# Ordering of the row-maximum reductions and the shift computation on the Vector engine in the cross-attention stage

A Trainium2 kernel in raw Bass, reviewed for correctness before it was run.

## The reference

~~~python
import numpy as np
import jax
import jax.numpy as jnp
def _softmax(x, axis=-1):
    return jax.nn.softmax(x, axis=axis)
def _gelu(x):
    return jax.nn.gelu(x, approximate=True)
def _silu(x):
    return jax.nn.silu(x)
def _sigmoid(x):
    return jax.nn.sigmoid(x)
def _layernorm(x, axis=-1, eps=1e-05):
    m = jnp.mean(x, axis=axis, keepdims=True)
    v = jnp.var(x, axis=axis, keepdims=True)
    return (x - m) / jnp.sqrt(v + eps)
def _scatter_add(tgt, idx, src, axis=0):
    return tgt.at[idx].add(src)
def _segment_sum(src, seg, n):
    return jax.ops.segment_sum(src, seg, n)
kernel_name = 'mk_decoder_postln_d1_seqx_r4_013bb0'
def setup_inputs(seed: int=0):
    np.random.seed(seed)
    _w = jnp.asarray
    def _rec_inputs():
        import jax
        import jax.numpy as jnp
        _rk = jax.random.key(seed)
        x = -0.0002928 + 1 * jax.random.normal(jax.random.fold_in(_rk, 1), (4, 1024, 256), jnp.float32)
        _lenS = 1024 - jax.random.randint(jax.random.fold_in(_rk, 7), (4,), 0, max(1, 1024 // 4) + 1, jnp.int32)
        _lenS2 = 77 - jax.random.randint(jax.random.fold_in(_rk, 8), (4,), 0, max(1, 77 // 4) + 1, jnp.int32)
        _ctx_1024P = jax.random.normal(jax.random.fold_in(_rk, 11), (4, 16, 256), jnp.float32)
        _ctx_1024c = jax.random.dirichlet(jax.random.fold_in(_rk, 511), 0.3 * jnp.ones((16,), jnp.float32), (4, 77))
        _ctx_1024t = jnp.einsum('bsk,bkd->bsd', _ctx_1024c, _ctx_1024P)
        _ctx_1024t = _ctx_1024t * jax.lax.rsqrt(jnp.mean(jnp.square(_ctx_1024t)) + 1e-12) * 0.953939
        ctx_1024 = -1.39393e-06 + 0.999914 * (_ctx_1024t + 0.3 * jax.random.normal(jax.random.fold_in(_rk, 611), (4, 77, 256), jnp.float32))
        _validS = jnp.arange(1024)[None, :] < _lenS[:, None]
        _validS2 = jnp.arange(77)[None, :] < _lenS2[:, None]
        _causal = jnp.tril(jnp.ones((1024, 1024), dtype=bool))
        mask_Bx1x1xS2_ik0 = jnp.where(jnp.broadcast_to(_validS2[:, None, None, :], (4, 1, 1, 77)), 0, 1).astype(jnp.int32)
        return (x, ctx_1024, mask_Bx1x1xS2_ik0)
    x, ctx_1024, mask_Bx1x1xS2_ik0 = _rec_inputs()
    def _L0_attn_setup():
        import jax, jax.numpy as jnp
        import numpy as np
        import math
        DIM = 256
        NUM_HEADS = 16
        HEAD_DIM = DIM // NUM_HEADS
        MAX_BIAS = 8.0
        SCALE = HEAD_DIM ** (-0.5)
        def _alibi_slopes(n):
            def pow2(n):
                start = 2.0 ** (-2.0 ** (-(math.log2(n) - 3)))
                return [start * start ** i for i in range(n)]
            if math.log2(n).is_integer():
                return pow2(n)
            c = 2 ** math.floor(math.log2(n))
            return pow2(c) + _alibi_slopes(2 * c)[0::2][:n - c]
        def _rotate_half(t):
            t1, t2 = jnp.split(t, 2, axis=-1)
            return jnp.concatenate([-t2, t1], axis=-1)
        key = jax.random.key(seed)
        k1, k2, k3, k4 = jax.random.split(key, 4)
        B, N, C = (2, 512, DIM)
        x = jax.random.normal(k1, (B, N, C), dtype=jnp.float32)
        qkv_w = jax.random.normal(k2, (3 * C, C), dtype=jnp.float32) * C ** (-0.5)
        proj_w = jax.random.normal(k3, (C, C), dtype=jnp.float32) * C ** (-0.5)
        proj_b = jax.random.normal(k4, (C,), dtype=jnp.float32) * 0.01
        slopes = jnp.asarray(np.array(_alibi_slopes(NUM_HEADS), dtype=np.float32))
        return {'x': x, 'qkv_w': qkv_w, 'proj_w': proj_w, 'proj_b': proj_b, 'slopes': slopes}
    _L0_attn_all = _L0_attn_setup()
    _L0_attn_in = {k: v for k, v in _L0_attn_all.items() if k in ('qkv_w', 'proj_w', 'proj_b', 'slopes')}
    del _L0_attn_all
    def _L0_xattn_setup():
        import jax, jax.numpy as jnp
        import numpy as np
        HEADS = 16
        D_MODEL = 256
        HEAD_DIM = D_MODEL // HEADS
        NEG = -1000000000000000.0
        def _split_heads(x):
            B, L, _ = x.shape
            return x.reshape(B, L, HEADS, HEAD_DIM).transpose(0, 2, 1, 3)
        key = jax.random.key(seed)
        ks = jax.random.split(key, 13)
        B, L = (2, 512)
        scale = 1.0 / np.sqrt(D_MODEL)
        inp = {'q': jax.random.normal(ks[0], (B, L, D_MODEL), jnp.float32), 'k': jax.random.normal(ks[1], (B, L, D_MODEL), jnp.float32), 'v': jax.random.normal(ks[2], (B, L, D_MODEL), jnp.float32), 'mask': jax.random.randint(ks[3], (B, 1, 1, L), 0, 2, jnp.int32), 'Wq': jax.random.normal(ks[4], (D_MODEL, D_MODEL), jnp.float32) * scale, 'bq': jax.random.normal(ks[5], (D_MODEL,), jnp.float32) * scale, 'Wk': jax.random.normal(ks[6], (D_MODEL, D_MODEL), jnp.float32) * scale, 'bk': jax.random.normal(ks[7], (D_MODEL,), jnp.float32) * scale, 'Wv': jax.random.normal(ks[8], (D_MODEL, D_MODEL), jnp.float32) * scale, 'bv': jax.random.normal(ks[9], (D_MODEL,), jnp.float32) * scale, 'Wo': jax.random.normal(ks[10], (D_MODEL, D_MODEL), jnp.float32) * scale, 'bo': jax.random.normal(ks[11], (D_MODEL,), jnp.float32) * scale}
        return inp
    _L0_xattn_all = _L0_xattn_setup()
    _L0_xattn_in = {k: v for k, v in _L0_xattn_all.items() if k in ('Wq', 'bq', 'Wk', 'bk', 'Wv', 'bv', 'Wo', 'bo')}
    del _L0_xattn_all
    def _L0_ffn_setup():
        import jax, jax.numpy as jnp
        import numpy as np
        B, T, C, E, K, CAP, H = (8, 512, 256, 8, 2, 1024, 1024)
        key = jax.random.key(seed)
        ks = jax.random.split(key, 6)
        s = 0.02
        return {'x': jax.random.normal(ks[0], (B, T, C), jnp.float32), 'rw1': s * jax.random.normal(ks[1], (C, H), jnp.float32), 'rb1': jnp.zeros((H,), jnp.float32), 'rw2': s * jax.random.normal(ks[2], (H, E), jnp.float32), 'rb2': jnp.zeros((E,), jnp.float32), 'ew1': s * jax.random.normal(ks[3], (E, C, H), jnp.float32), 'eb1': jnp.zeros((E, H), jnp.float32), 'ew2': s * jax.random.normal(ks[4], (E, H, C), jnp.float32), 'eb2': jnp.zeros((E, C), jnp.float32)}
    _L0_ffn_all = _L0_ffn_setup()
    _L0_ffn_in = {k: v for k, v in _L0_ffn_all.items() if k in ('rw1', 'rb1', 'rw2', 'rb2', 'ew1', 'eb1', 'ew2', 'eb2')}
    del _L0_ffn_all
    return {'x': x, 'ctx_1024': ctx_1024, 'mask_Bx1x1xS2_ik0': mask_Bx1x1xS2_ik0, 'L0_attn_qkv_w': _L0_attn_in['qkv_w'], 'L0_attn_proj_w': _L0_attn_in['proj_w'], 'L0_attn_proj_b': _L0_attn_in['proj_b'], 'L0_attn_slopes': _L0_attn_in['slopes'], 'L0_xattn_Wq': _L0_xattn_in['Wq'], 'L0_xattn_bq': _L0_xattn_in['bq'], 'L0_xattn_Wk': _L0_xattn_in['Wk'], 'L0_xattn_bk': _L0_xattn_in['bk'], 'L0_xattn_Wv': _L0_xattn_in['Wv'], 'L0_xattn_bv': _L0_xattn_in['bv'], 'L0_xattn_Wo': _L0_xattn_in['Wo'], 'L0_xattn_bo': _L0_xattn_in['bo'], 'L0_ffn_rw1': _L0_ffn_in['rw1'], 'L0_ffn_rb1': _L0_ffn_in['rb1'], 'L0_ffn_rw2': _L0_ffn_in['rw2'], 'L0_ffn_rb2': _L0_ffn_in['rb2'], 'L0_ffn_ew1': _L0_ffn_in['ew1'], 'L0_ffn_eb1': _L0_ffn_in['eb1'], 'L0_ffn_ew2': _L0_ffn_in['ew2'], 'L0_ffn_eb2': _L0_ffn_in['eb2']}
def reference(x, ctx_1024, mask_Bx1x1xS2_ik0, L0_attn_qkv_w, L0_attn_proj_w, L0_attn_proj_b, L0_attn_slopes, L0_xattn_Wq, L0_xattn_bq, L0_xattn_Wk, L0_xattn_bk, L0_xattn_Wv, L0_xattn_bv, L0_xattn_Wo, L0_xattn_bo, L0_ffn_rw1, L0_ffn_rb1, L0_ffn_rw2, L0_ffn_rb2, L0_ffn_ew1, L0_ffn_eb1, L0_ffn_ew2, L0_ffn_eb2):
    import jax
    import jax.numpy as jnp
    def _L0_attn_ref(x, qkv_w, proj_w, proj_b, slopes):
        import jax, jax.numpy as jnp
        import numpy as np
        import math
        DIM = 256
        NUM_HEADS = 16
        HEAD_DIM = DIM // NUM_HEADS
        MAX_BIAS = 8.0
        SCALE = HEAD_DIM ** (-0.5)
        def _alibi_slopes(n):
            def pow2(n):
                start = 2.0 ** (-2.0 ** (-(math.log2(n) - 3)))
                return [start * start ** i for i in range(n)]
            if math.log2(n).is_integer():
                return pow2(n)
            c = 2 ** math.floor(math.log2(n))
            return pow2(c) + _alibi_slopes(2 * c)[0::2][:n - c]
        def _rotate_half(t):
            t1, t2 = jnp.split(t, 2, axis=-1)
            return jnp.concatenate([-t2, t1], axis=-1)
        B, N, C = x.shape
        H, D = (NUM_HEADS, HEAD_DIM)
        qkv = (x @ qkv_w.T).reshape(B, N, 3, H, D).transpose(2, 0, 3, 1, 4)
        q, k, v = (qkv[0], qkv[1], qkv[2])
        inv_freq = 1.0 / 10000.0 ** (jnp.arange(0, D, 2, dtype=jnp.float32) / D)
        freqs = jnp.arange(N, dtype=jnp.float32)[:, None] * inv_freq[None, :]
        sin = jnp.tile(jnp.sin(freqs), (1, 2))
        cos = jnp.tile(jnp.cos(freqs), (1, 2))
        q = q * cos + _rotate_half(q) * sin
        k = k * cos + _rotate_half(k) * sin
        attn = jnp.einsum('bhqd,bhkd->bhqk', q, k) * SCALE
        pos = jnp.arange(N, dtype=jnp.float32)
        diff = pos[None, :] - pos[:, None]
        diff = jnp.where(diff > 0, 0.0, diff)
        alibi = diff[None, :, :] * slopes[:, None, None] * MAX_BIAS
        attn = attn + alibi[None]
        w = jax.nn.softmax(attn, axis=-1)
        out = jnp.einsum('bhqk,bhkd->bhqd', w, v)
        out = out.transpose(0, 2, 1, 3).reshape(B, N, C)
        return out @ proj_w.T + proj_b
    def _L0_xattn_ref(q, k, v, mask, Wq, bq, Wk, bk, Wv, bv, Wo, bo):
        import jax, jax.numpy as jnp
        import numpy as np
        HEADS = 16
        D_MODEL = 256
        HEAD_DIM = D_MODEL // HEADS
        NEG = -1000000000000000.0
        def _split_heads(x):
            B, L, _ = x.shape
            return x.reshape(B, L, HEADS, HEAD_DIM).transpose(0, 2, 1, 3)
        B, L, _ = q.shape
        qh = _split_heads(q @ Wq.T + bq)
        kh = _split_heads(k @ Wk.T + bk)
        vh = _split_heads(v @ Wv.T + bv)
        scores = jnp.einsum('bhqd,bhkd->bhqk', qh, kh) / jnp.sqrt(jnp.float32(HEAD_DIM))
        scores = scores + mask.astype(scores.dtype) * NEG
        weights = jax.nn.softmax(scores, axis=-1)
        attn = jnp.einsum('bhqk,bhkd->bhqd', weights, vh)
        attn = attn.transpose(0, 2, 1, 3).reshape(B, L, D_MODEL)
        return attn @ Wo.T + bo
    def _L0_ffn_ref(x, rw1, rb1, rw2, rb2, ew1, eb1, ew2, eb2):
        import jax, jax.numpy as jnp
        import numpy as np
        B, T, C, E, K, CAP, H = (8, 512, 256, 8, 2, 1024, 1024)
        Bx, Tx, Cx = x.shape
        N = Bx * Tx
        logits = jax.nn.relu(x @ rw1 + rb1) @ rw2 + rb2
        vals, ids = jax.lax.top_k(logits, K)
        probs = jax.nn.softmax(vals, axis=-1)
        ids_f = ids.reshape(N * K)
        probs_f = probs.reshape(N * K)
        xr = jnp.repeat(x.reshape(N, Cx), K, axis=0)
        m = jax.nn.one_hot(ids_f, E, dtype=jnp.int32)
        pos = jnp.cumsum(m, axis=0) - 1
        pos_tok = jnp.take_along_axis(pos, ids_f[:, None], axis=1)[:, 0]
        keep = (pos_tok < CAP).astype(x.dtype)
        pos_c = jnp.clip(pos_tok, 0, CAP - 1)
        disp = jnp.zeros((E, CAP, Cx), x.dtype).at[ids_f, pos_c].add(xr * keep[:, None])
        h = jax.nn.relu(jnp.einsum('enc,ech->enh', disp, ew1) + eb1[:, None, :])
        eo = jnp.einsum('enh,ehc->enc', h, ew2) + eb2[:, None, :]
        y = eo[ids_f, pos_c] * (probs_f * keep)[:, None]
        return y.reshape(Bx, Tx, K, Cx).sum(axis=2)
    x = _layernorm(x + _L0_attn_ref(x, L0_attn_qkv_w, L0_attn_proj_w, L0_attn_proj_b, L0_attn_slopes), axis=-1)
    x = _layernorm(x + _L0_xattn_ref(x, ctx_1024, ctx_1024, mask_Bx1x1xS2_ik0, L0_xattn_Wq, L0_xattn_bq, L0_xattn_Wk, L0_xattn_bk, L0_xattn_Wv, L0_xattn_bv, L0_xattn_Wo, L0_xattn_bo), axis=-1)
    x = _layernorm(x + _L0_ffn_ref(x, L0_ffn_rw1, L0_ffn_rb1, L0_ffn_rw2, L0_ffn_rb2, L0_ffn_ew1, L0_ffn_eb1, L0_ffn_ew2, L0_ffn_eb2), axis=-1)
    return x
_drawn_inputs = setup_inputs
def setup_inputs(seed=0):
    import zlib
    import numpy as np
    out = dict(_drawn_inputs(seed))
    spreads = {'L0_ffn_rb1': (0.0, 0.1),
     'L0_ffn_rb2': (0.0, 0.1),
     'L0_ffn_eb1': (0.0, 0.335),
     'L0_ffn_eb2': (0.0, 0.1)}
    factors = {'L0_attn_proj_b': 5.184, 'L0_xattn_bq': 3.277, 'L0_xattn_bk': 8.0}
    for name, (base, spread) in spreads.items():
        noise = np.random.default_rng([zlib.crc32(name.encode()), seed]).standard_normal(out[name].shape)
        drawn = base * np.exp(spread * noise) if base else spread * noise
        out[name] = jnp.asarray(drawn.astype(out[name].dtype))
    for name, factor in factors.items():
        out[name] = (out[name] * factor).astype(out[name].dtype)
    return out
~~~

## The kernel before

This version failed with a data race:

~~~text
RaceCondition: Single-core race (core 0)
WRITE(cr_top) without proper synchronization with prior op READ(cr_top) which is DVE instruction #1068, but this WRITE is only synchronized with DVE instructions through #1067.
Prior Instruction I-18113 : DVE TensorScalarPtr wait:S[cr_top_step]>=1 out=[dt.float32r@cr_neg_set+16:[[128, 128], [32, 4], [1, 16]]] in=[dt.float32@cr_top_set:[[64, 128], [1, 64]], -1, dt.float32@cr_neg_set:[[128, 128], [32, 4], [1, 16]]] op0=AluOpType.mult reverse0=False op1=AluOpType.subtract reverse1=False apply_transpose=False is_tensor_scalar_addr=False is_scalar_tensor_tensor=True is_tensor_tensor_scan=False negate_second_output=False  update:S[cr_top_step]++1
Current Instruction I-18115 : DVE TensorReduce wait:S[cr_m_full]>=9 out=[dt.float32@cr_top_set:[[64, 128], [8, 2], [1, 4]]] in=[dt.float32@cr_m_ps_set:[[1024, 128], [512, 2], [78, 4], [1, 77]]] op=AluOpType.max axis=AxisListType.X  update:S[cr_m_free]++1
~~~

Parts that the change does not touch are left out, as marked.

~~~python
import numpy as np
import concourse.bass as bass
from concourse import mybir
from contextlib import ExitStack
F32 = mybir.dt.float32
F32R = mybir.dt.float32r
BF16 = mybir.dt.bfloat16
I32 = mybir.dt.int32
U32 = mybir.dt.uint32
ALU = mybir.AluOpType
ACT = mybir.ActivationFunctionType
AX = mybir.AxisListType
P = 128
B, S, C = 4, 1024, 256
T = B * S
TT = T // P
H, D = 16, 16
CK = C // P
CH = 512
TPC = CH // P
CHUNKS = T // CH
HG = 4
NG = B * H // HG
KT = S // P
VW = D + 1
CW = C + 4
class Scope:
# ... lines 28 to 34 left out
    def sb(self, name, shape, dt):
        return self.ctx.enter_context(self.nc.sbuf_tensor(f"{self.stage}_{name}", shape, dt))
    def pb(self, name, shape=(P, 512), dt=F32):
        return self.ctx.enter_context(self.nc.psum_tensor(f"{self.stage}_{name}", list(shape), dt))
    def sem(self, name):
        return self.ctx.enter_context(self.nc.semaphore(f"{self.stage}_{name}"))
# ... lines 41 to 65 left out
BIAS_ROWS = 6
ROW_BIAS, ROW_LOW, ROW_TOP, ROWS = 32, 44, 60, 62
STACK_DMAS = 26
PAIRS = H // 2
TAB = 2 * PAIRS * BIAS_ROWS
KINDS = 4
# ... lines 72 to 329 left out
STEPS = 2 * KT
TILES = 4 * STEPS
UNITS = 2 * STEPS
SETS = 3
BANKS = 3
# ... lines 335 to 338 left out
RING_SLOTS = 2
# ... lines 340 to 363 left out
PLACES = ring_places()
def stage_attention(nc, io, keep):
    with Scope(nc, "att") as s:
# ... lines 367 to 393 left out
        ring_free = s.sem("ring_free")
        top_step = s.sem("top_step")
        top_ready = s.sem("top_ready")
        top_copied = s.sem("top_copied")
# ... lines 398 to 504 left out
        def _(dve):
# ... lines 506 to 511 left out
            def top_parts(g, half, place):
                dve.wait_ge(ring_free, place.at + 1 + RING_SLOTS)
                nc.vector.tensor_reduce(top[:, :], row_max[half][:, :, :], AX.X, ALU.max).then_inc(top_step, 1)
                dve.wait_ge(top_step, 4 * g.n + 2 * half + 1)
                nc.vector.tensor_scalar(neg_top[:, 0, :], top[:, :], -1.0, None, ALU.mult).then_inc(top_step, 1)
                dve.wait_ge(top_step, 4 * g.n + 2 * half + 2)
                nc.vector.scalar_tensor_tensor(neg_top[:, 1, :], top[:, :], -1.0, neg_top[:, 0, :].bitcast(F32),
                                               ALU.mult, ALU.subtract).then_inc(top_ready, 1)
# ... lines 520 to 671 left out
EPS = 1e-5
# ... lines 673 to 931 left out
L = 77
NEG = -1000000000000000.0
VP = 32
LP = L + 1
LEAD = 14
HALVES = 2 * TPC
ROW_SHIFT, ROW_MASK, ROWS_MAX, ROWS_EXP = 48, 50, 52, 50
S_BANKS, E_SETS, Q_SETS = 3, 5, 4
def has(n):
    return 0 <= n < CHUNKS
def cross_slots():
    order = [("v", 0, 0), ("v", 1, 0), ("top", 0, 0)]
    for n in range(CHUNKS + 2):
        at = {1: [("r", n - 2, 1)], 2: [("t", n - 1, 0), ("t", n - 1, 1), ("top", n + 1, 0)], 4: [("o", n - 1, 0), ("t", n - 1, 2)],
              5: [("t", n - 1, 3)], 6: [("r", n - 1, 0)], 7: [("o", n - 1, 1)]}
        for u in range(HALVES):
            order += [key for key in at.get(u, []) if has(key[1])]
    return order
# ... lines 950 to 957 left out
TURNS = turns()
def stage_cross(nc, io):
    with Scope(nc, "cr") as s:
# ... lines 961 to 1018 left out
        m_full, m_free = s.sem("m_full"), s.sem("m_free")
        top_step, top_copied = s.sem("top_step"), s.sem("top_copied")
        turn_full, turn_free = s.sem("turn_full"), s.sem("turn_free")
        s_done, exp_done = s.sem("s_done"), s.sem("exp_done")
# ... lines 1023 to 1026 left out
        block = s.block()
        def max_half(h):
            n, rest = divmod(h, HALVES)
            return n, qst[n % Q_SETS], n // 2, rest // 2, rest % 2 * HG
        def key_bank(j):
            banks = [x[:, :] for x in s_ps] + [a_ps[:, :], m_ps[:, 0, :], m_ps[:, 1, :]] + [x[:, :] for x in turn_ps]
            return banks[j][:, 0:B * L]
        def exp_lag(p):
            return (p - E_SETS) // 2 + 1
        @block.sync
        def _(sp):
            def load_stack(n):
                i = n % Q_SETS
                if n >= Q_SETS:
                    sp.wait_ge(s_done, H * (n - Q_SETS) + H)
                else:
                    sp.wait_ge(pool_done, n + 1)
                for part, row in ((0, 0), (0, 16), (1, 32)):
                    for side in range(2):
                        src = io["q2_scr"][n, part].rearrange("k (j s d) t -> s d (k j) t", s=2, d=D)[side]
                        at = 64 * side + row
                        sp.dma_start(qst[i][at:at + D, :, :].bitcast(F32), src).then_inc(q_in[n], 16)
            def load_x(n):
                if n:
                    sp.wait_ge(x_in, 16 * n)
                if n >= 2:
                    sp.wait_ge(turn_free, TURNS["r", n - 2, 1].freed)
                sp.dma_start(x1[n % 2][:, :, :], chunk_rows(io["x1_scr"], n)).then_inc(x_in, 16)
            def move_top(n):
                i = n % 2
                sp.wait_ge(top_copied, n + 1)
                sp.dma_start(io["shift_scr"][i], neg_t[i][:, :].bitcast(F32)).then_inc(top_out, 16)
                sp.wait_ge(top_out, 16 * n + 16)
                for side in range(2):
                    row = 64 * side + ROW_SHIFT
                    sp.dma_start(qst[n % Q_SETS][row:row + 2, :, :].bitcast(F32),
                                 io["shift_scr"][i].rearrange("(a s j) t -> s a j t", a=2, s=2)[side]).then_inc(top_in[i], 16)
            def store(n):
                if n:
                    sp.wait_ge(out_done, 16 * n)
                sp.wait_ge(x2_done, n + 1)
                sp.dma_start(chunk_rows(io["x2_scr"][0:T], n), x2[n % 2][:, :, :]).then_inc(out_done, 16)
            sp.dma_start(ctx[:, :, :], io["ctxT"].rearrange("(c p) n -> p c n", p=P)).then_inc(ctx_in, 16)
            sp.dma_start(wk_raw[:, :, :], io["wkT"].rearrange("(c p) n -> p c n", p=P)).then_inc(ctx_in, 16)
            sp.dma_start(mask_i[:, :], io["mask"]).then_inc(const_in, 16)
            sp.dma_start(mask_raw[:, :], io["mask_row"]).then_inc(const_in, 16)
            sp.dma_start(bk[:, :], io["bk_stack"]).then_inc(const_in, 16)
            sp.dma_start(kinds[:, :], io["kinds"]).then_inc(const_in, 16)
            sp.dma_start(key_i[:, :], io["maskT"]).then_inc(const_in, 16)
            load_stack(0)
            sp.dma_start(wv_raw[:, :, :], io["wvT"].rearrange("(c p) n -> p c n", p=P)).then_inc(wv_in, 16)
            sp.dma_start(bv[:, :], io["bv"].partition_broadcast(P)).then_inc(wv_in, 16)
            sp.dma_start(ident[:, :], io["ident"]).then_inc(late_in, 16)
            load_stack(1)
            sp.dma_start(bo[:, :], io["bo"].partition_broadcast(P)).then_inc(late_in, 16)
            sp.dma_start(wo_raw[:, :, :], io["woT"].rearrange("(c p) n -> p c n", p=P)).then_inc(late_in, 16)
            load_x(0)
            load_stack(2)
            move_top(0)
            for n in range(CHUNKS + 2):
                if has(n + 3):
                    load_stack(n + 3)
                if 1 <= n < CHUNKS:
                    load_x(n)
                if has(n + 1):
                    move_top(n + 1)
                if has(n - 2):
                    store(n - 2)
            sp.wait_ge(out_done, 16 * CHUNKS)
        @block.gpsimd
        def _(pool):
            for i in range(Q_SETS):
                if i == 2:
                    pool.wait_ge(turn_full, 2)
                pool.memset(qst[i][:, :, :].bitcast(F32), 1.0).then_inc(pool_done, 1)
            pool.wait_ge(late_in, 48)
            for n in range(CHUNKS):
                pool.wait_ge(x_in, 16 * n + 16)
                if n >= 2:
                    pool.wait_ge(x2_done, n - 1)
                pool.tensor_tensor(x1[n % 2][:, :, :], x1[n % 2][:, :, :], bo[:, :].unsqueeze(1).to_broadcast([P, TPC, C]), ALU.add).then_inc(pool_done, 1)
        @block.scalar
        def _(act):
            act.wait_ge(ctx_in, 32)
            nc.scalar.activation(ctx_hi, ctx[:, :, :], ACT.Copy).then_inc(hi_done, 1)
            act.wait_ge(prep, 1)
            for c in range(CK):
                heads = w_hi[:, c, :].rearrange("p (h u d) -> p h u d", h=H, u=4)[:, :, 0:3, :]
                nc.scalar.activation(heads, wk_raw[:, c, :].rearrange("p (h d) -> p h d", h=H).unsqueeze(2).to_broadcast([P, H, 3, D]),
                                     ACT.Copy).then_inc(hi_done, 1)
            act.wait_ge(wv_in, 32)
            nc.scalar.activation(wv_hi, wv_raw[:, :, :], ACT.Copy).then_inc(hi_done, 1)
            act.wait_ge(const_in, 80)
            def key_exp(j):
                act.wait_ge(k_step, 2 * j + 2)
                nc.scalar.activation(k_exp[:, j, :, :], k_max[:, j, :, 0:L].bitcast(F32), ACT.Identity, bias=kinds[:, 2:3]).then_inc(hi_done, 1)
            for j in range(PAIRS):
                act.wait_ge(k_done, j + 1)
                if j >= 2:
                    act.wait_ge(k_step, 2 * j - 2)
                nc.scalar.activation(k_high[j % 2][:, :], key_bank(j), ACT.Identity, bias=bk[:, j:j + 1]).then_inc(k_high_done, 1)
                if j >= 2:
                    key_exp(j - 2)
            for j in (PAIRS - 2, PAIRS - 1):
                key_exp(j)
            act.wait_ge(late_in, 48)
            nc.scalar.activation(wo_hi[:, :, :], wo_raw[:, :, :], ACT.Copy).then_inc(hi_done, 1)
            def copy_top(n):
                turn = TURNS["top", n, 0]
                act.wait_ge(turn_full, turn.at + 1)
                if n >= 2:
                    act.wait_ge(top_out, 16 * (n - 1))
                nc.scalar.activation(neg_t[n % 2][:, :], turn_ps[turn.bank][0:4 * PAIRS, :], ACT.Copy).then_inc(top_copied, 1)
            def weights(n, j):
                p = PAIRS * n + j
                for side in range(2):
                    v = 2 * p + side
                    act.wait_ge(s_done, v + 1)
                    if side == 0 and p >= E_SETS:
                        act.wait_ge(pv_done, exp_lag(p))
                    nc.scalar.activation(e[p % E_SETS][:, side, :], s_ps[v % S_BANKS][0:L, :], ACT.Exp,
                                         bias=key_bias[:, n // 2:n // 2 + 1]).then_inc(exp_done, 1)
            def copy_acc(n, g):
                act.wait_ge(pv_done, HG * n + g + 1)
                if n >= 2:
                    act.wait_ge(turn_full, TURNS["t", n - 2, 3].at + 1)
                nc.scalar.activation(acc[n % 2][g][:, :], a_ps[:, :], ACT.Copy).then_inc(acc_done, 1)
            def split_o(n, half):
                turn = TURNS["o", n, half]
                act.wait_ge(turn_full, turn.at + 1)
                nc.scalar.activation(o_hi[half][:, :, :], turn_ps[turn.bank][:, :].rearrange("p (c t) -> p c t", c=CK), ACT.Copy).then_inc(o_hi_done, 1)
            copy_top(0)
            act.wait_ge(prep, 5)
            for n in range(CHUNKS + 2):
                for u in range(HALVES):
                    if u == 0 and has(n - 2):
                        split_o(n - 2, 1)
                    if has(n):
                        weights(n, u)
                    if u == 0 and has(n - 1):
                        copy_acc(n - 1, 3)
                    if u == 2 and has(n + 1):
                        copy_top(n + 1)
                    if u == 3 and has(n):
                        copy_acc(n, 0)
                    if u == 4 and has(n - 1):
                        split_o(n - 1, 0)
                    if u == 4 and has(n - 2):
                        norm.take_root(act, n - 2)
                    if u == 5 and has(n):
                        copy_acc(n, 1)
                    if u == 7 and has(n):
                        copy_acc(n, 2)
        @block.vector
        def _(dve):
            for x in (w_hi, w_lo):
                pads = x.rearrange("p c (h u d) -> p c h u d", h=H, u=4)[:, :, :, 3, :].bitcast(F32)
                ins = nc.vector.memset(pads, 0.0)
            ins.then_inc(prep, 1)
            nc.vector.memset(k_max[:, :, :, L:LP].bitcast(F32), 0.0)
            nc.vector.memset(v_all[:, :, :, :], 0.0).then_inc(prep, 1)
            dve.wait_ge(prep, 2)
            nc.vector.memset(v_all[:, :, :, D:D + 1], 1.0)
            dve.wait_ge(hi_done, 1)
            nc.vector.tensor_tensor(ctx_lo, ctx[:, :, :], ctx_hi.bitcast(F32), ALU.subtract).then_inc(lo_done, 1)
            for c in range(CK):
                dve.wait_ge(hi_done, c + 2)
                hi, lo = (x[:, c, :].rearrange("p (h u d) -> p h u d", h=H, u=4)[:, :, 0:3, :] for x in (w_hi, w_lo))
                nc.vector.tensor_tensor(lo, wk_raw[:, c, :].rearrange("p (h d) -> p h d", h=H).unsqueeze(2).to_broadcast([P, H, 3, D]),
                                        hi.bitcast(F32), ALU.subtract).then_inc(lo_done, 1)
            dve.wait_ge(const_in, 80)
            nc.vector.tensor_copy(key_bias[:, :], key_i[:, :]).then_inc(prep, 1)
            nc.vector.tensor_copy(mask_f[:, :], mask_i[:, :]).then_inc(prep, 1)
            dve.wait_ge(prep, 4)
            nc.vector.tensor_scalar(key_bias[:, :], key_bias[:, :], NEG, None, ALU.mult).then_inc(prep, 1)
            nc.vector.tensor_scalar(mask_f[:, :], mask_f[:, :], NEG, None, ALU.mult).then_inc(prep, 1)
            dve.wait_ge(prep, 6)
            nc.vector.tensor_copy(mask_hi[:, :], mask_f[:, :]).then_inc(prep, 1)
            dve.wait_ge(prep, 7)
            nc.vector.tensor_tensor(mask_lo[:, :], mask_f[:, :], mask_hi[:, :].bitcast(F32), ALU.subtract).then_inc(prep, 1)
            nc.vector.tensor_copy(mask_row[:, :], mask_raw[:, :]).then_inc(prep, 1)
            dve.wait_ge(hi_done, 4)
            nc.vector.tensor_tensor(wv_lo, wv_raw[:, :, :], wv_hi.bitcast(F32), ALU.subtract).then_inc(lo_done, 1)
            for j in range(PAIRS):
                dve.wait_ge(k_high_done, j + 1)
                nc.vector.tensor_scalar(k_low[j % 2][:, :], key_bank(j), bk[:, j:j + 1], kinds[:, 0:1], ALU.add, ALU.mult).then_inc(k_step, 1)
                dve.wait_ge(k_step, 2 * j + 1)
                nc.vector.scalar_tensor_tensor(k_max[:, j, :, 0:L], k_high[j % 2][:, :].bitcast(F32).rearrange("p (b l) -> p b l", b=B), kinds[:, 1:2],
                                               k_low[j % 2][:, :].rearrange("p (b l) -> p b l", b=B),
                                               ALU.mult, ALU.add).then_inc(k_step, 1)
            def take_values(i):
                turn = TURNS["v", i, 0]
                dve.wait_ge(turn_full, turn.at + 1)
                for k in range(2):
                    ins = nc.vector.tensor_tensor(v_all[:, 2 * i + k, :, 0:D], turn_ps[turn.bank][0:L, k * C:(k + 1) * C].rearrange("p (h d) -> p h d", h=H),
                                                  bv[0:L, :].rearrange("p (h d) -> p h d", h=H), ALU.add)
                ins.then_inc(turn_free, 1)
            def maxima(h):
                n, _, _, t, first = max_half(h)
                dve.wait_ge(m_full, h + 1)
                nc.vector.tensor_reduce(top[:, t, :, first:first + HG], m_ps[:, :, 0:HG * LP].rearrange("p s (j l) -> p s j l", l=LP)[:, :, :, 0:L], AX.X, ALU.max).then_inc(m_free, 1)
            def shifts(n):
                dve.wait_ge(m_free, HALVES * n + HALVES)
                if n:
                    dve.wait_ge(turn_full, TURNS["top", n - 1, 0].at + 1)
                heads = top[:, :, :, :].rearrange("p t s j -> p t (s j)")
                nc.vector.tensor_scalar(neg[:, :, 0, :], heads, -1.0, None, ALU.mult).then_inc(top_step, 1)
                dve.wait_ge(top_step, 2 * n + 1)
                nc.vector.scalar_tensor_tensor(neg[:, :, 1, :], heads, -1.0, neg[:, :, 0, :].bitcast(F32), ALU.mult, ALU.subtract).then_inc(top_step, 1)
            def normalise(n, t):
                turn = TURNS["t", n, t]
                dve.wait_ge(turn_full, turn.at + 1)
                heads = turn_ps[turn.bank][:, :].rearrange("p (h e) -> p h e", e=VP)
                nc.vector.reciprocal(rec[t % 2][:, :], heads[:, :, D]).then_inc(rec_done, 1)
                dve.wait_ge(rec_done, TPC * n + t + 1)
                nc.vector.tensor_tensor(o[t][:, :].rearrange("p (h d) -> p h d", h=H), heads[:, :, 0:D],
                                        rec[t % 2][:, :].unsqueeze(2).to_broadcast([P, H, D]), ALU.mult).then_inc(turn_free, 1)
            def split_o(n, half):
                turn = TURNS["o", n, half]
                dve.wait_ge(o_hi_done, 2 * n + half + 1)
                nc.vector.tensor_tensor(o_lo[half][:, :, :], turn_ps[turn.bank][:, :].rearrange("p (c t) -> p c t", c=CK),
                                        o_hi[half][:, :, :].bitcast(F32), ALU.subtract).then_inc(turn_free, 1)
            def residual(n, half):
                turn, tiles = TURNS["r", n, half], slice(2 * half, 2 * half + 2)
                dve.wait_ge(turn_full, turn.at + 1)
                dve.wait_ge(pool_done, Q_SETS + n + 1)
                nc.vector.tensor_tensor(res[:, tiles, :], turn_ps[turn.bank][:, :].rearrange("p (t e) -> p t e", t=2),
                                        x1[n % 2][:, tiles, :], ALU.add).then_inc(turn_free, 1)
                dve.wait_ge(turn_free, turn.freed)
                norm.gather(dve, n, res, range(2 * half, 2 * half + 2), half == 1)
            for h in range(LEAD):
                if h == 2:
                    for i in range(2):
                        take_values(i)
                maxima(h)
                if h == HALVES - 1:
                    shifts(0)
            dve.wait_ge(hi_done, 5 + PAIRS)
            nc.vector.tensor_tensor(wo_lo[:, :, :], wo_raw[:, :, :], wo_hi[:, :, :].bitcast(F32), ALU.subtract).then_inc(lo_done, 1)
            for n in range(CHUNKS + 2):
                for u in range(HALVES):
                    h = HALVES * n + u + LEAD
                    if h < HALVES * CHUNKS:
                        maxima(h)
                        if h % HALVES == HALVES - 1:
                            shifts(h // HALVES)
                    if u == 0 and has(n - 2):
                        split_o(n - 2, 1)
                    if u == 1 and has(n - 2):
                        residual(n - 2, 1)
                    if u == 2 and has(n - 1):
                        normalise(n - 1, 0)
                        normalise(n - 1, 1)
                    if u == 3 and has(n - 2):
                        norm.spread(dve, n - 2)
                    if u == 4 and has(n - 1):
                        split_o(n - 1, 0)
                        normalise(n - 1, 2)
                    if u == 5 and has(n - 1):
                        normalise(n - 1, 3)
                    if u == 5 and has(n - 2):
                        norm.invert(dve, n - 2)
                    if u == 6 and has(n - 2):
                        if n >= 4:
                            dve.wait_ge(out_done, 16 * (n - 3))
                        norm.rows(dve, n - 2, res, x2[n % 2]).then_inc(x2_done, 1)
                    if u == 7 and has(n - 1):
                        residual(n - 1, 0)
        @block.tensor
        def _(pe):
            def wait_turn(turn):
                if turn.before is None:
                    return
                if turn.before[0] == "top":
                    pe.wait_ge(top_copied, turn.before[1] + 1)
                else:
                    pe.wait_ge(turn_free, TURNS[turn.before].freed)
            def max_pairs(h):
                n, q, b, t, first = max_half(h)
                if h % HALVES == 0:
                    pe.wait_ge(q_in[n], STACKED)
                if h:
                    pe.wait_ge(m_free, h)
                for j in range(HG):
                    for side in range(2):
                        rows = slice(64 * side, 64 * side + ROWS_MAX)
                        ins = nc.tensor.matmul(m_ps[:, side, j * LP:(j + 1) * LP], q[rows, first + j, t * P:(t + 1) * P],
                                               k_max[rows, first + j, b, :], start=True, stop=True)
                ins.then_inc(m_full, 1)
            def transpose_top(n):
                turn = TURNS["top", n, 0]
                pe.wait_ge(top_step, 2 * n + 2)
                wait_turn(turn)
                for t in range(TPC):
                    ins = nc.tensor.transpose(turn_ps[turn.bank][0:4 * PAIRS, t * P:(t + 1) * P],
                                              neg[:, t, :, :].rearrange("p a h -> p (a h)").bitcast(F32), ident[:, :])
                ins.then_inc(turn_full, 1)
            def scores(n, j):
                if j == 0:
                    pe.wait_ge(top_in[n % 2], 32 * (n // 2) + 32)
                for side in range(2):
                    rows, v = slice(64 * side, 64 * side + ROWS_EXP), H * n + 2 * j + side
                    if v >= S_BANKS:
                        pe.wait_ge(exp_done, v - S_BANKS + 1)
                    nc.tensor.matmul(s_ps[v % S_BANKS][0:L, :], k_exp[rows, j, n // 2, :], qst[n % Q_SETS][rows, j, :],
                                     start=True, stop=True).then_inc(s_done, 1)
            def values(n, g):
                pe.wait_ge(exp_done, H * n + HG * g + HG)
                if HG * n + g:
                    pe.wait_ge(acc_done, HG * n + g)
                for h in range(HG):
                    ins = nc.tensor.matmul(a_ps[VP * h:VP * h + VP, :], v_all[:, n // 2, HG * g + h, :],
                                           e[(PAIRS * n + 2 * g + h // 2) % E_SETS][:, h % 2, :], start=True, stop=True)
                ins.then_inc(pv_done, 1)
            def transpose_acc(n, t):
                turn = TURNS["t", n, t]
                pe.wait_ge(acc_done, HG * n + HG)
                wait_turn(turn)
                for g in range(HG):
                    ins = nc.tensor.transpose(turn_ps[turn.bank][:, g * P:(g + 1) * P], acc[n % 2][g][:, t * P:(t + 1) * P], ident[:, :])
                ins.then_inc(turn_full, 1)
            def turn_back(n, half):
                turn = TURNS["o", n, half]
                pe.wait_ge(turn_free, TURNS["t", n, 2 * half + 1].freed)
                wait_turn(turn)
                for c in range(CK):
                    for t in range(2):
                        ins = nc.tensor.transpose(turn_ps[turn.bank][:, (2 * c + t) * P:(2 * c + t + 1) * P],
                                                  o[2 * half + t][:, c * P:(c + 1) * P], ident[:, :])
                ins.then_inc(turn_full, 1)
            def project(n, half):
                turn = TURNS["r", n, half]
                pe.wait_ge(turn_free, TURNS["o", n, half].freed)
                wait_turn(turn)
                for t in range(2):
                    prods = [(a[:, k, t * P:(t + 1) * P], b[:, k, :]) for k in range(CK)
                             for a, b in parts3(o_hi[half], o_lo[half], wo_hi, wo_lo)]
                    for j, (a, b) in enumerate(prods):
                        ins = nc.tensor.matmul(turn_ps[turn.bank][:, t * C:(t + 1) * C], a, b, start=(j == 0), stop=(j == len(prods) - 1))
                ins.then_inc(turn_full, 1)
            pe.wait_ge(lo_done, 3)
            pe.wait_ge(prep, 9)
            for j in range(PAIRS):
                cols = slice(j * P, (j + 1) * P)
                prods = [(b[:, k, cols], a[:, k, :]) for k in range(CK) for a, b in parts3(ctx_hi, ctx_lo, w_hi, w_lo)]
                prods += [(mask_row[:, :], x[:, :]) for x in (mask_hi, mask_lo)]
                for i, (a, b) in enumerate(prods):
                    ins = nc.tensor.matmul(key_bank(j), a, b, start=(i == 0), stop=(i == len(prods) - 1))
                ins.then_inc(k_done, 1)
            pe.wait_ge(k_step, 2 * PAIRS)
            for h in range(2):
                max_pairs(h)
            pe.wait_ge(lo_done, 4)
            for i in range(2):
                for k in range(2):
                    b = 2 * i + k
                    prods = [(x[:, c, b * L:(b + 1) * L], y[:, c, :]) for c in range(CK) for x, y in parts3(ctx_hi, ctx_lo, wv_hi, wv_lo)]
                    for j, (x, y) in enumerate(prods):
                        ins = nc.tensor.matmul(turn_ps[i][0:L, k * C:(k + 1) * C], x, y, start=(j == 0), stop=(j == len(prods) - 1))
                ins.then_inc(turn_full, 1)
            pe.wait_ge(late_in, 48)
            for h in range(2, LEAD):
                max_pairs(h)
                if h == HALVES:
                    transpose_top(0)
            pe.wait_ge(hi_done, 4 + PAIRS)
            pe.wait_ge(lo_done, 5)
            for n in range(CHUNKS + 2):
                for u in range(HALVES):
                    h = HALVES * n + u + LEAD
                    if h < HALVES * CHUNKS:
                        max_pairs(h)
                    if has(n):
                        scores(n, u)
                    if u == 0 and has(n - 1):
                        values(n - 1, 3)
                    if u == 1 and has(n - 2):
                        project(n - 2, 1)
                    if u == 2 and has(n - 1):
                        transpose_acc(n - 1, 0)
                        transpose_acc(n - 1, 1)
                    if u == 2 and has(n + 1):
                        transpose_top(n + 1)
                    if u == 3 and has(n):
                        values(n, 0)
                    if u == 4 and has(n - 1):
                        turn_back(n - 1, 0)
                        transpose_acc(n - 1, 2)
                    if u == 5 and has(n):
                        values(n, 1)
                    if u == 5 and has(n - 1):
                        transpose_acc(n - 1, 3)
                    if u == 6 and has(n - 1):
                        project(n - 1, 0)
                    if u == 7 and has(n):
                        values(n, 2)
                    if u == 7 and has(n - 1):
                        turn_back(n - 1, 1)
E = 8
CAP = 1024
HID = 1024
HM = HID // P
SLOTS = E * CAP
SPARE = CH
# ... lines 1431 to 1696 left out
SHARE_STEPS = 3
PROJECTED, STACKED, ROUTED = 32, 128, 32
# ... lines 1699 to 1959 left out
def consts():
# ... lines 1961 to 1965 left out
    cos, sin = np.tile(cos, (1, 2)), np.concatenate([-sin, sin], 1)
# ... lines 1967 to 1984 left out
    past = np.tile(np.stack(halves, 2), (2, 1, 1, 1))
# ... lines 1986 to 1990 left out
    return {
# ... lines 1992 to 1999 left out
        "bias_tab": np.tile(f(8) * tab[:, None], (1, PAIRS, 1, 1)).reshape(TAB, S),
# ... lines 2001 to 2012 left out
_DRAM_IN = {
# ... lines 2014 to 2022 left out
    "slope_rep": ("L0_attn_slopes", lambda a: np.tile(np.repeat(a.reshape(2, PAIRS), BIAS_ROWS, 1), (1, 2)).T),
# ... lines 2024 to 2040 left out
def build(nc, io):
    nc.disable_value_cache = True
    def scratch(name, shape):
        io[name] = nc.dram_tensor(name, shape, F32, kind="Internal").ap()
# ... lines 2045 to 2053 left out
    with nc.semaphore("apart") as apart, ExitStack() as rows:
        io["apart"] = apart
        io["chunk_in"] = [rows.enter_context(nc.semaphore(f"chunk_in{n}")) for n in range(CHUNKS)]
# ... lines 2057 to 2076 left out
def kernel(**inputs):
# ... lines 2078 to 2082 left out
    io = {name: nc.dram_tensor(name, a.shape, mybir.dt.from_np(a.dtype), kind="ExternalInput").ap() for name, a in arrays.items()}
    io["out"] = nc.dram_tensor("out", (T, C), F32, kind="ExternalOutput").ap()
# ... lines 2085 to 2088 left out
~~~

## The change

The cross-attention stage reduces each chunk's score maxima into the single buffer `top`, and `shifts` then turns `top` into a negated high and low pair in `neg`. The change makes the first reduction of every later chunk wait until both shift instructions of the previous chunk have completed. It uses the existing `top_step` semaphore, which rises by two per chunk. The rest of the pipelined schedule stays as it was.

~~~diff
--- before.py
+++ after.py
@@ -1223,8 +1223,10 @@
                 ins.then_inc(turn_free, 1)
             def maxima(h):
                 n, _, _, t, first = max_half(h)
                 dve.wait_ge(m_full, h + 1)
+                if n and h % HALVES == 0:
+                    dve.wait_ge(top_step, 2 * n)
                 nc.vector.tensor_reduce(top[:, t, :, first:first + HG], m_ps[:, :, 0:HG * LP].rearrange("p s (j l) -> p s j l", l=LP)[:, :, :, 0:L], AX.X, ALU.max).then_inc(m_free, 1)
             def shifts(n):
                 dve.wait_ge(m_free, HALVES * n + HALVES)
                 if n:
~~~

## The check

The check is the build for the chip, then a run in the instruction-level simulator with its race detector on. The run must end, and the outputs must be finite and agree with the reference within bounds. The ways it can end:

A. it passes
B. a data race: two accesses to the same memory (SBUF, PSUM or DRAM) that nothing orders, a PSUM bank conflict among them
C. a semaphore race: a wait that different increments can meet, or an increment or clear that is not ordered with a wait and can change what the wait sees
D. deadlock or hang: instructions wait on each other for ever, whether the build finds the cycle, the simulator stops, or the run times out
E. NaN or inf turns up in an output or on the way
F. wrong values: finite, but they differ from the reference by more than the check allows
G. a read of memory that was never written or still holds another tile's data, or an access out of bounds
H. the build refuses the kernel: no space, an operand or instruction that the hardware rules do not allow, or a check of the builder such as low-precision accumulation
I. the chip stops the program with an error

## The review, before the run

**The reported hazard.** `shifts(n)` reads `top` in two DVE instructions, each with `.then_inc(top_step, 1)`. Before `maxima(8n)`, exactly 2n increments have been issued. `dve.wait_ge(top_step, 2 * n)` therefore covers the `scalar_tensor_tensor` of `shifts(n-1)`. For h = 8 the wait is 2, which covers #1068. Later reductions of the chunk follow in queue order and write disjoint blocks. All increments come from DVE in order, so the wait is unambiguous. It looks only at earlier DVE work, so it adds no cycle.

**`neg`.** `shifts(n)` waits for `turn_full` of `top` n-1 before overwriting. `transpose_top` waits for `top_step` 2n+2. Safe.

**`m_ps`.** PE waits `m_free` ≥ h and DVE waits `m_full` ≥ h+1. Safe.

**Turn banks.** PE issues r1, t0, t1, top, o0, t2, t3, r0, o1 in each trip. DVE frees them in the same order, with `top` freed by ACT. No cycle found, including the last trips. The body of `turns()` is not shown.

**`rec`, `o`, `o_hi`, `o_lo`.** Each reuse is behind a PE turn that already waited for the earlier reader. For example, t3 follows `turn_back(n,0)`, which waits for t1 to be freed. Safe.

**`e`, `s_ps`, `a_ps`, `acc`.** `exp_lag` gives (p-5)//2+1, the group holding pair p-5. The `acc_done` and `pv_done` counts match. Safe.

**`qst`, `shift_scr`, `neg_t`.** `move_top(n)` follows all of the chunk's max matmuls through `top_copied`. `load_stack(n)` waits for all 16 scores of n-4. Reuse of `shift_scr` is ordered through `top_in`, PE and ACT. Safe.

**`x1`, `x2`.** `load_x` waits for residual (n-2, 1). `rows` waits for `out_done` of the store two chunks back. Safe.

**`res`, the least trusted place.** It is indexed only by tile (`res[:, tiles, :]`), with no chunk parity. In trip N, u = 6 runs `norm.rows(dve, n - 2, res, ...)`, which reads all four tiles. At u = 7, `residual(N-1, 0)` overwrites tiles 0 and 1. Both are DVE instructions, and the old report shows that queue order alone does not satisfy the detector for a read followed by a write.

The waits in front of that write are these:

- `turn_full` for r(N-1, 0). PE's `project` waited for o0 at u = 4. Its preceding `max_pairs(8N+20)` waited only for `maxima(8N+19)`, at u = 5. Both precede `rows`.
- `pool_done` ≥ Q_SETS + N. Pool chunk N-1 waits `x2_done` ≥ N-2, which is `rows(N-3)`. That is one chunk too old; a two-buffer `res` would fit this count.
- `maxima(8N+21)`, where it exists (N ≤ 5). Its `m_full` depends on `m_free` from `maxima(8N+20)`, which DVE issues before `rows` at u = 6. For N ≥ 6 there is no reduction at u = 7.

The SP store does wait for `rows(N-2)`, but only the next trip's loads, `move_top` and store follow it. The first exposed pair is `rows(0)` against `residual(1, 0)` in trip 2. The old run stopped at h = 8, long before that point. Residual half 1 is safe, because `dve.wait_ge(turn_free, turn.freed)` after half 0 drains everything earlier.

Two things could close this gap. The hidden body of `norm.rows` might wait between its `res` reads and its last instruction. The detector might also accept DVE order at a distance of several instructions. The code's own habit of waiting on `prep` at distance two argues against the second.

**Numerics, shapes, uninitialised reads.** The change adds only a wait, so none of these move. Stale shift rows in `qst` should meet zero key rows during the maxima. `v_all` pads are cleared.

Chances: A 0.34, B 0.54, C 0.02, D 0.03, E 0.01, F 0.03, G 0.01, H 0.01, I 0.01.

Forecast: B

## The result

The version failed with a data race.

~~~text
RaceCondition: Single-core race (core 0)
WRITE(cr_res) without proper synchronization with prior op READ(cr_res) which is DVE instruction #1139, but this WRITE is only synchronized with DVE instructions through #1138.
Prior Instruction I-18260 : DVE TensorScalarPtr wait:S[cr_norm_step]>=7 out=[dt.float32@cr_x20_set:[[1024, 128], [1, 256]]] in=[dt.float32@cr_res_set:[[1024, 128], [1, 256]], dt.float32@cr_mv_set:[[8, 128], [1, 1]], dt.float32@cr_inv_set:[[4, 128], [1, 1]]] op0=AluOpType.subtract reverse0=False op1=AluOpType.mult reverse1=False apply_transpose=False is_tensor_scalar_addr=False is_scalar_tensor_tensor=False is_tensor_tensor_scan=False negate_second_output=False 
Current Instruction I-18268 : DVE TensorTensor wait:S[cr_pool_done]>=6 out=[dt.float32@cr_res_set:[[1024, 128], [1, 512]]] in=[dt.float32@cr_turn_ps1_set:[[512, 128], [1, 512]], dt.float32@cr_x11_set:[[1024, 128], [1, 512]]] op=AluOpType.add  update:S[cr_turn_free]++1
~~~

## The repair

A later version passed the same check. Against the failing version:

~~~diff
--- before.py
+++ after.py
@@ -1246,18 +1246,20 @@
             def split_o(n, half):
                 turn = TURNS["o", n, half]
                 dve.wait_ge(o_hi_done, 2 * n + half + 1)
                 nc.vector.tensor_tensor(o_lo[half][:, :, :], turn_ps[turn.bank][:, :].rearrange("p (c t) -> p c t", c=CK),
                                         o_hi[half][:, :, :].bitcast(F32), ALU.subtract).then_inc(turn_free, 1)
             def residual(n, half):
                 turn, tiles = TURNS["r", n, half], slice(2 * half, 2 * half + 2)
                 dve.wait_ge(turn_full, turn.at + 1)
                 dve.wait_ge(pool_done, Q_SETS + n + 1)
+                if n:
+                    dve.wait_ge(x2_done, n)
                 nc.vector.tensor_tensor(res[:, tiles, :], turn_ps[turn.bank][:, :].rearrange("p (t e) -> p t e", t=2),
                                         x1[n % 2][:, tiles, :], ALU.add).then_inc(turn_free, 1)
                 dve.wait_ge(turn_free, turn.freed)
                 norm.gather(dve, n, res, range(2 * half, 2 * half + 2), half == 1)
             for h in range(LEAD):
                 if h == 2:
                     for i in range(2):
                         take_values(i)
                 maxima(h)
~~~

## Why

**Which instructions the report names.** The current instruction waits on `S[cr_pool_done]>=6`. In `residual`, the line `dve.wait_ge(pool_done, Q_SETS + n + 1)` gives 4 + n + 1 = 6, so n = 1, and its input `cr_x11` is `x1[1]`. Its 512 output columns start at the beginning of `cr_res`, which is tiles 0 and 1. It is therefore `residual(1, 0)`, issued in trip 2 at u = 7.

The prior instruction reads one 256-column tile from the start of `cr_res` and writes `cr_x20`. That is the tile 0 read of `norm.rows(dve, n - 2, res, x2[n % 2])` in the same trip at u = 6, for chunk 0.

**The fault.** `res` is a single buffer, indexed as `res[:, tiles, :]` with no chunk parity. `residual(n, 0)` overwrites tiles that `rows(n-1)` read one step earlier. Both run on the Vector engine, but the detector does not take queue order alone as ordering a read before a later write.

**What the write does wait for, with numbers for trip 2.**

- At u = 6 DVE issues `maxima(36)` (8·2 + 6 + 14) and then `rows(0)`.
- At u = 7 DVE issues `maxima(37)` and then `residual(1, 0)`.
- `maxima(37)` waits for `m_full` ≥ 38. PE's `max_pairs(37)` raises it after `pe.wait_ge(m_free, h)` with h = 37. That count is met when `maxima(36)` completes, so the chain covers DVE only up to `maxima(36)`.
- The `r` turn reaches less far. `project(1, 0)` follows `max_pairs(36)`, which waits for `maxima(35)`.
- The pool adds nothing. Its `x2_done` wait is under `if n >= 2`, and chunk 1 does not take it.

The chain ends just in front of `rows(0)`. This agrees with "only synchronized with DVE instructions through #1138" when the read is #1139. The match is exact if the tile 0 read is the first instruction of `norm.rows`, whose body is left out.

**The change itself.** The added `dve.wait_ge(top_step, 2 * n)` is not the cause. The earlier report stopped at `maxima(8)`; this run passed that point and reached the next hazard of the same kind. The passing version leaves that line in place.

**The repair.** The lines that remove the fault are `if n:` and `dve.wait_ge(x2_done, n)`. `x2_done` rises once per chunk, on the instruction that `norm.rows` returns. Before `residual(n, 0)`, exactly `rows(0)` to `rows(n-1)` have been issued, so n is reached only when the last of them has finished. For n = 1 the wait is `x2_done` ≥ 1, which covers the reported read. Chunk 0 has no earlier reader, hence `if n:`.

The awaited increments come from earlier DVE instructions, so no cycle is added. For half 1 the wait is redundant: `dve.wait_ge(turn_free, turn.freed)` after half 0 already covers the DVE work up to half 0's add, `rows(n-1)` included.

The repair orders the two accesses with a real semaphore; it does not hide the access from the detector. A two-buffer `res` would also fit the pool's wait count, but that is not run.

**Not settled.** The run stopped at the first pair. By the same count, `rows(n-1)` against `residual(n, 0)` is exposed for the later chunks too, but the failing version was not run that far.

## On a chip

Nothing shown establishes harm on a chip. The Trainium skill's page "VectorE: DVE Perf Modes" measures stale data for a read that follows a write on the same engine without a semaphore; here an older read is followed by a later write in the same in-order queue, with at least `maxima(37)` between them in the code. The detector's objection is certain, while damage to `res` on silicon is neither shown nor excluded.

## The review in hindsight

The review named the cause, the buffer, the exact pair and the right letter. The deciding step was to look past the changed line for other single buffers that DVE reads and then rewrites, and to notice that `res` is "indexed only by tile" with "no chunk parity".

It then followed each wait in front of the write back to the DVE instruction it covers. The line "Its `m_full` depends on `m_free` from `maxima(8N+20)`, which DVE issues before `rows` at u = 6" gives `maxima(36)` for N = 2, which fits the report's #1138.

It also saw that the earlier run had stopped at h = 8, so that report said nothing about later buffers. Both escapes it left open are now closed for the tile 0 read: no wait inside `norm.rows` or after it covered that read, and the detector did not accept DVE order even with another reduction between the read and the write.

One small imprecision: "Pool chunk N-1 waits `x2_done` ≥ N-2" does not literally hold for the first exposed pair, because `if n >= 2` means chunk 1 has no such wait. The conclusion is unaffected.

## What to carry to other kernels

When a fix adds one missing wait for a read followed by a write on the same engine, look for the same pattern in every other single buffer of that stage, because the detector stops at the first pair it meets. For each overwrite, follow its waits through the other engines back to the last instruction of its own engine that they cover, and compare that with the last reader. A chain that passes through a neighbouring pipeline can end just short of the reader, as the `m_free` chain did here in front of `rows(0)`.
